# A change to a kernel

A Trainium2 kernel in raw Bass. Each change is traced through the code before it is run; then its result is given, and at the end why.

## The inputs

From the reference program:

~~~python
kernel_name = 'mk_adaln_d1_jaxref_r2_9c056e'
~~~

The reference program's inputs, by name, type and shape:

~~~text
L0_attn_x: float32 [8, 1024, 512]
L0_attn_wq: float32 [4, 512, 128]
L0_attn_wk: float32 [4, 512, 128]
L0_attn_wv: float32 [4, 512, 128]
L0_attn_wo: float32 [512, 512]
L0_ffn_W1: float32 [512, 2048]
L0_ffn_b1: float32 [2048]
L0_ffn_W2: float32 [2048, 512]
L0_ffn_b2: float32 [512]
L0_c: float32 [8, 512]
L0_wmod: float32 [512, 3072]
~~~

## The kernel

This version passes the check below. Parts that the changes do not touch are left out, as marked.

~~~python
from contextlib import ExitStack
import numpy as np
import concourse.bass as bass
from concourse import mybir
F32 = mybir.dt.float32
F32R = mybir.dt.float32r
BF16 = mybir.dt.bfloat16
ALU = mybir.AluOpType
ACT = mybir.ActivationFunctionType
AX = mybir.AxisListType
P = 128
B, T, D = 8, 1024, 512
H, DH = 4, 128
INTER = 2048
KB = D // P
NT = T // P
IB = INTER // P
ROT = DH // 2
HALF = ROT // 2
# ... lines 20 to 22 left out
CW = 512
TILES = CW // P
CHUNKS = B * T // CW
HEADS = B * H
SLOTS = 12
SA, CA, GA, SB, CB, GB, B2G = range(7)
BLOCKS = [("E", 0), ("O", 0), ("V", 0), ("S", 0), ("S", 1), ("V", 1),
          ("E", 1), ("O", 1), ("V", 2), ("S", 2), ("S", 3), ("V", 3)]
# ... lines 31 to 36 stand in the diff
LAST_SLOT = SLOTS * HEADS + LAG - 1
SUM_AT, MEAN_AT, CENTER_AT, SQUARE_AT, VAR_AT, ROW_AT = 4, 5, 6, 7, 8, 9
NORM_AT = [11, 12, 13, 14]
W_PIECES = IB // 2
W1_AT, W2_AT = [1, 2, 3, 4], [0, 2, 5, 6, 7, 8, 9]
# ... lines 42 to 49 stand in the diff
    "relu": 203, "h2T1": 3, "aT": 19, "tmp0": 171, "w2_stage": 3,
}
def p_column(i):
    return P * (i * (i + 1) // 2)
def chunk_of(c):
    g, k = divmod(c, SLOTS)
# ... lines 56 to 64 left out
def output_at(slot):
    g, k = divmod(slot, SLOTS)
    b, h = divmod(g, H)
    where = {B - 1: OUTPUT_EARLY, B: OUTPUT_LAST}.get(b, OUTPUT_AT)
    if b == 0 or (h, k) not in where:
# ... lines 70 to 77 stand in the diff
    rstd_d = nc.dram_tensor("ln2_rstd", [CHUNKS, CW], F32, kind="Internal").ap()
    with ExitStack() as ctx:
# ... lines 80 to 83 left out
        def placed(name, where, shape, dt=F32):
            return nc.alloc_sbuf_tensor_at(name, shape, dt, offset=base + int(where * KIB))
# ... lines 86 to 90 left out
        def sem(name):
            return ctx.enter_context(nc.semaphore(name))
# ... lines 93 to 120 left out
        weight_stage = placed("weight_stage", PLACE["weight_stage"], [P, 3, KB, D])
        wmod = [placed("wmod0", PLACE["wmod0"], [P, KB, 2 * D]), placed("wmod1", PLACE["wmod1"], [P, KB, 2 * D])]
        rows = [placed("mod_rows0", PLACE["rows0"], [B, 2, D]), placed("mod_rows1", PLACE["rows1"], [B, 2, D])]
        hT_hi = [placed(f"hT{j}_hi", PLACE[f"hT{j}"], [P, KB, CW], F32R) for j in range(2)]
        hT_lo = [placed(f"hT{j}_lo", PLACE[f"hT{j}"] + 8, [P, KB, CW], F32R) for j in range(2)]
        xt = placed("xt", PLACE["xt"], [P, 2, KB, CW])
        xn = placed("xn", PLACE["xn"], [P, 2, TILES, D])
# ... lines 128 to 136 stand in the diff
        probs = placed("probs", PLACE["probs"], [P, p_column(NT)])
        wo_hi = placed("wo_hi", PLACE["wo_hi"], [P, H, D], F32R)
        wo_lo = placed("wo_lo", PLACE["wo_lo"], [P, H, D], F32R)
        wo_stage = placed("wo_stage", PLACE["wo_stage"], [P, H, D])
        oT_hi = [placed(f"oT{j}_hi", PLACE[f"oT{j}"], [P, H, T], F32R) for j in range(2)]
        oT_lo = [placed(f"oT{j}_lo", PLACE[f"oT{j}"] + 16, [P, H, T], F32R) for j in range(2)]
# ... lines 143 to 181 left out
        wmod_in = [sem(f"wmod{j}_loaded") for j in range(3)]
        weights_in = [sem(f"weights{j}_loaded") for j in range(3)]
# ... lines 184 to 188 left out
        mod_turned, mod_done = sem("mod_turned"), sem("mod_columns_done")
# ... lines 190 to 193 left out
        xn_in = [sem(f"xn{j}_loaded") for j in range(2)]
        xt_in = [sem(f"xt{j}_loaded") for j in range(2)]
        mr_in = [sem(f"mean_rstd_rows{j}_loaded") for j in range(2)]
        stat_out = sem("stats_stored")
        bn_done, mv_done, eps_done, rstd_done = sem("bn_done"), sem("mv_done"), sem("eps_done"), sem("rstd_done")
        centred, scaled = sem("x_centred"), sem("x_scaled")
# ... lines 200 to 212 stand in the diff
        pT_done, pT_hi_done, pT_lo_done = sem("pT_done"), sem("pT_hi_done"), sem("pT_lo_done")
        pv_done, oT_hi_done, oT_lo_done = sem("pv_done"), sem("oT_hi_done"), sem("oT_lo_done")
        y_done, x1_done = sem("y_done"), sem("x1_done")
        res_in = [sem(f"x_res{j}_loaded") for j in range(RES)]
        x1_out = [sem(f"x1_{j}_stored") for j in range(RES)]
        w1_in = [sem(f"w1_stage{j}_loaded") for j in range(2)]
        w1_hi_made, w1_lo_made = sem("w1_hi_made"), sem("w1_lo_made")
        w2_in = [sem(f"w2_stage{j}_loaded") for j in range(4)]
        w2_hi_made, w2_lo_made = sem("w2_hi_made"), sem("w2_lo_made")
        xg_in = [sem(f"x1_group{j}_loaded") for j in range(2)]
# ... lines 223 to 233 left out
        z_done, summed = sem("z_done"), sem("out_summed")
        def three(pe, out, a_hi, a_lo, b_hi, b_lo, start, stop):
# ... lines 236 to 241 stand in the diff
            return n * 8 + [("E", 0), ("O", 0), ("S", 0), ("S", 1), ("E", 1), ("O", 1), ("S", 2), ("S", 3)].index((kind, j))
        def stored_before(index, slot, ring_size):
            return (index - slot + ring_size - 1) // ring_size
        block = ctx.enter_context(nc.Block())
        @block.sync
        def _(sp):
            def load_xn(n):
                b, c = divmod(n, 2)
                if n >= 2:
                    sp.wait_ge(bn_done, TILES * (n - 1))
# ... lines 252 to 264 left out
            def load_stats(n):
                sp.wait_ge(stat_out, 16 * TILES * (n + 1))
                if n >= 2:
                    sp.wait_ge(scaled, KB * (n - 1))
                sp.dma_start(mr[:, n % 2].rearrange("p s t -> p (s t)"),
                             stat_d[n].rearrange("s i p -> (s i p)").partition_broadcast(P)).then_inc(mr_in[n % 2], 16)
            def store_qk(n, kind, j):
# ... lines 272 to 287 stand in the diff
                    sp.wait_ge(weights_lo, 2)
                    sp.wait_ge(weights_lo_pool, 1)
                if j == 2:
                    sp.wait_ge(mod_turned, 2)
# ... lines 292 to 324 stand in the diff
                if u == 0:
                    sp.wait_ge(block_done, len(BLOCKS) * CHUNKS)
# ... lines 327 to 329 left out
            def store_x1(u):
                b, j = divmod(u, 8)
                c, m = divmod(j, KB)
# ... lines 333 to 338 stand in the diff
                             ).then_inc(w1_in[m % 2], 16)
            def load_w2(m):
                if m == 0:
                    sp.wait_ge(y_done, 8 * B)
# ... lines 343 to 346 left out
            def load_group(f):
                b, c = divmod(f, 2)
                for slot in range(RES):
                    sp.wait_ge(x1_out[slot], 16 * stored_before(8 * b + 4 * (c + 1), slot, RES))
# ... lines 351 to 380 left out
            for j in range(3):
                for kb in range(KB):
                    sp.dma_start(weight_stage[:, j, kb, :], t["wqkv"][j, kb * P:(kb + 1) * P, :]).then_inc(weights_in[j], 16)
# ... lines 384 to 386 left out
            sp.dma_start(cos[:], t["cos"]).then_inc(tables_in, 16)
            sp.dma_start(sin[:], t["sin"]).then_inc(tables_in, 16)
# ... lines 389 to 398 left out
            for n in range(CHUNKS):
                if n + 3 < CHUNKS:
                    load_xn(n + 3)
                if 0 < n and n + 1 < CHUNKS:
                    load_xt(n + 1)
# ... lines 404 to 413 stand in the diff
                store_qk(n, "E", 0)
                store_qk(n, "O", 0)
                store_qk(n, "S", 0)
                if n + 2 < CHUNKS:
                    load_stats(n + 2)
                store_qk(n, "S", 1)
# ... lines 420 to 422 left out
                store_qk(n, "O", 1)
                store_qk(n, "S", 2)
# ... lines 425 to 430 stand in the diff
                load_res(u)
            for slot in range(8, LAST_SLOT + 1):
                g, at = divmod(slot, SLOTS)
                before = output_at(slot - 1)
                if before is not None:
                    u = before[0]
# ... lines 437 to 446 stand in the diff
                    load_w1(0)
# ... lines 448 to 481 left out
        def _(pe):
# ... lines 483 to 491 left out
            def turn_modulation(j):
# ... lines 493 to 501 left out
                ins.then_inc(mod_turned, 1)
            def project(n, s):
                kind, j = BLOCKS[s]
# ... lines 505 to 512 left out
                if index >= 4:
# ... lines 514 to 522 stand in the diff
                    if kind == "V":
                        cols = slice(j * P, (j + 1) * P)
                        ins = three(pe, ring[index % 4], hi[:, kb, cols], lo[:, kb, cols], wv_hi[:, kb, :], wv_lo[:, kb, :],
                                    kb == 0, kb == KB - 1)
                    else:
                        w = WEIGHT_COLUMN[kind, j]
                        cols = slice(w * P, (w + 1) * P)
                        ins = three(pe, ring[index % 4], wqk_hi[:, kb, cols], wqk_lo[:, kb, cols], hi[:, kb, :], lo[:, kb, :],
                                    kb == 0, kb == KB - 1)
                ins.then_inc(block_done, 1)
# ... lines 533 to 539 stand in the diff
                    pe.wait_ge(masks_made, 1)
                    pe.wait_ge(mod_done, 3)
                rows_ = slice(i * P, (i + 1) * P)
                for c in range(0, (i + 1) * P, 512):
                    end = min((i + 1) * P, c + 512)
                    diagonal = end == (i + 1) * P
                    ins = three(pe, s_ps[n % 2][:, c:end], q[par][:, 0, rows_], q[par][:, 1, rows_],
# ... lines 547 to 549 left out
                ins.then_inc(scores_done, 1)
            def turn_probs(c):
                g, group, j = chunk_of(c)
                if j == 0 and group == 0:
                    pe.wait_ge(norm_done, NT * g + 4)
                if j == 0 and group == 1:
                    pe.wait_ge(norm_done, NT * g + 7)
                    pe.wait_ge(last_norm_done, g + 1)
                if j == 4 and group == 1:
                    pe.wait_ge(norm_done, NT * g + 8)
                if c >= 2:
                    pe.wait_ge(pT_lo_done, c - 1)
                for i in range(max(j, 4 * group), 4 * group + 4):
                    col = p_column(i) + j * P
                    o = (i - 4 * group) * P
                    ins = pe.transpose(pT_ps[c % 2][:, o:o + P], probs[:, col:col + P], ident[:])
                ins.then_inc(pT_done, 1)
            def attend(c):
# ... lines 568 to 574 stand in the diff
                    used = outputs_before(SLOTS * g + LAG + (0 if group == 0 else 4))
# ... lines 576 to 578 left out
                c0 = max(0, j - 4 * group) * P
                three(pe, o_ps[1 - group][:, c0:], v[g % 2][:, j, 0, :], v[g % 2][:, j, 1, :],
                      pT_hi[:, c % 2, c0:], pT_lo[:, c % 2, c0:], j == 0, j == 4 * group + 3).then_inc(pv_done, 1)
            def output(u, where):
                b, j = divmod(u, 8)
                c, m = divmod(j, KB)
                if u == 0:
                    pe.wait_ge(wo_lo_made, H)
                pe.wait_ge(oT_lo_done, max(2 * (H * b + H - 1) + c + 1, where["groups"]))
# ... lines 588 to 594 left out
            def statistics(f, out, made, done):
                pe.wait_ge(made, f + 1)
                pe.matmul(out, mean_of[:], tmp(f)["hi"][:], start=True, stop=False)
                pe.matmul(out, mean_of[:], tmp(f)["lo"][:], start=False, stop=True).then_inc(done, 1)
# ... lines 599 to 625 left out
            def filler(slot):
# ... lines 627 to 630 left out
                if unit:
                    g, at = divmod(slot, SLOTS)
# ... lines 633 to 636 left out
            for n in range(CHUNKS):
                for s in range(len(BLOCKS)):
# ... lines 639 to 641 left out
                    if n in (2, 5) and s == 1:
# ... lines 643 to 650 stand in the diff
                if c + 1 < SLOTS * HEADS:
# ... lines 652 to 655 left out
                if slot == LAST_SLOT - 10:
                    pe.wait_ge(exp_done, NT * HEADS)
# ... lines 658 to 676 left out
        def _(act):
            def modulation(j):
                act.wait_ge(mod_multiplied, j + 1)
                if j > 1:
                    act.wait_ge(mod_turned, j)
                act.activation(rows[j > 0][:].rearrange("b r d -> b (r d)"), mod_ps[0:B, :], ACT.Copy).then_inc(mod_copied, 1)
            def weights_high(j):
                hi = wv_hi[:] if j == 2 else wqk_hi[:, :, j * D:(j + 1) * D]
                act.wait_ge(weights_in[j], 16 * KB)
                act.activation(hi, weight_stage[:, j], ACT.Copy, scale=1.0 / DH if j == 0 else 1.0).then_inc(weights_hi, 1)
            def normalised(n, kb):
                b = n // 2
                index = n * KB + kb
                if kb == 0 and n >= 2:
                    act.wait_ge(block_done, len(BLOCKS) * (n - 1))
# ... lines 692 to 694 left out
                act.activation(xt[:, n % 2, kb, :], xt[:, n % 2, kb, :], ACT.Identity, scale=column(CA, kb, b),
# ... lines 696 to 725 stand in the diff
            def exps(g, i):
                n, par = g * NT + i, g % 2
                width = (i + 1) * P
                act.wait_ge(max_done, n + 1)
                if n == 0:
                    act.wait_ge(hT_lo_done, KB * CHUNKS)
                    act.wait_ge(block_done, len(BLOCKS) * (CHUNKS - 1))
                if g > 0:
                    act.wait_ge(pT_done, SLOTS * (g - 1) + (i if i < 4 else 4 + i) + 1)
                if g > 1 and i == 0:
                    act.wait_ge(inv_done, NT * (g - 1))
                act.activation(probs[:, p_column(i):p_column(i + 1)], s_ps[n % 2][:, 0:width], ACT.Exp,
                               bias=neg_max[:, par, i:i + 1], accum_out=row_sum[:, par, i:i + 1]).then_inc(exp_done, 1)
            def turned_high(c):
                g, group, j = chunk_of(c)
                c0 = max(0, j - 4 * group) * P
                act.wait_ge(pT_done, c + 1)
                if c >= 2:
                    act.wait_ge(pv_done, c - 1)
                act.activation(pT_hi[:, c % 2, c0:], pT_ps[c % 2][:, c0:], ACT.Copy).then_inc(pT_hi_done, 1)
            def attended_high(c):
                g, group, j = chunk_of(c)
                b, h = divmod(g, H)
                if j != 4 * group + 3:
                    return
# ... lines 751 to 759 stand in the diff
                c = slot - LAG
                if 0 <= c + 1 < SLOTS * HEADS:
                    turned_high(c + 1)
                found = scores_at(slot - 1)
                if found:
# ... lines 765 to 770 stand in the diff
                    act.wait_ge(pair_sum, 2 * (f + 1))
# ... lines 772 to 777 left out
            def variance_row(f):
                act.wait_ge(var_done, f + 1)
                act.activation(tmp(f)["row"][:], var_ps[0:1, :], ACT.Copy).then_inc(row_done, 1)
            def normalised2(f, m):
# ... lines 782 to 784 left out
                if index == 0:
                    act.wait_ge(pv_done, SLOTS * (HEADS - 1))
# ... lines 787 to 789 left out
                act.activation(h2T_hi[f % 2][:, m, :], xc[:, m, :], ACT.Copy).then_inc(h2T_hi_done, 1)
            def w1_high(m):
                if m == 0:
                    act.wait_ge(y_done, 8 * (B - 1))
                act.wait_ge(w1_in[m % 2], 16 * (m // 2 + 1))
                act.activation(w1_hi[:, 2 * m:2 * m + 2], w1_stage[:, m % 2], ACT.Copy).then_inc(w1_hi_made, 1)
            def w2_high(m):
                act.wait_ge(w2_in[m % 4], 16 * (m // 4 + 1))
                act.activation(w2_hi[:, 2 * m:2 * m + 2], w2_stage[:, m % 4], ACT.Copy).then_inc(w2_hi_made, 1)
# ... lines 799 to 808 left out
            act.activation(mean_of[:], mask[:], ACT.Copy).then_inc(mean_made, 1)
# ... lines 810 to 813 left out
                normalised(0, kb)
# ... lines 815 to 825 stand in the diff
                        slot_work(s - 4)
                if n in (1, 4):
                    modulation(1 if n == 1 else 2)
            for slot in range(8, LAST_SLOT + 1):
# ... lines 830 to 832 left out
                if slot == LAST_SLOT - 12:
                    act.wait_ge(pair_sum, 2)
                    act.activation(tmp(0)["hi"][:], tmp(0)["sum"][:], ACT.Copy).then_inc(sum_hi, 1)
# ... lines 836 to 841 left out
                if slot == LAST_SLOT - 6:
                    act.wait_ge(square_steps, 2)
                    act.activation(tmp(0)["hi"][:], tmp(0)["sum"][:], ACT.Copy).then_inc(square_hi, 1)
# ... lines 845 to 874 left out
        def _(dve):
# ... lines 876 to 881 left out
            def modulation(j):
                dve.wait_ge(mod_turned, j + 1)
                raw = mod_cols_ps[:, 0:2 * KB * B].rearrange("p (r m b) -> p r m b", r=2, m=KB)
                first, second = 2 * j, 2 * j + 1
# ... lines 886 to 916 left out
            def centre(n, kb):
# ... lines 918 to 921 left out
                dve.tensor_tensor(x, x, mr[:, n % 2, 0, :], ALU.subtract).then_inc(centred, 1)
            def hT_low(n, kb):
                dve.wait_ge(hT_hi_done, n * KB + kb + 1)
                dve.tensor_tensor(hT_lo[n % 2][:, kb, :], xt[:, n % 2, kb, :], hT_hi[n % 2][:, kb, :].bitcast(F32),
                                  ALU.subtract).then_inc(hT_lo_done, 1)
            def block_low(n, s):
                kind, j = BLOCKS[s]
                index = n * len(BLOCKS) + s
                ps = ring[index % 4]
                cols = slice(n % 2 * CW, (n % 2 + 1) * CW)
                if kind == "E":
                    if n == 0 and j == 0:
                        dve.wait_ge(tables_in, 32)
                    if n > 0 or j > 0:
                        dve.wait_ge(rotated_done, n * 4 + 2 * j)
                    dve.wait_ge(block_done, index + 1)
                    dve.tensor_tensor(products[:, 0, :], ps, cos[:, cols], ALU.mult)
                    dve.tensor_tensor(products[:, 1, :], ps, sin[:, cols], ALU.mult)
                elif kind == "O":
# ... lines 941 to 956 stand in the diff
                dve.tensor_reduce(neg_max[:, g % 2, i:i + 1], s_ps[n % 2][:, 0:(i + 1) * P], AX.X, ALU.max,
                                  negate=True).then_inc(max_done, 1)
            def inverse(g, i):
                dve.wait_ge(exp_done, g * NT + i + 1)
                if g > 1 and i == 0:
                    dve.wait_ge(norm_done, NT * (g - 1))
                dve.reciprocal(inv_sum[:, g % 2, i:i + 1], row_sum[:, g % 2, i:i + 1]).then_inc(inv_done, 1)
                if i == NT - 1:
                    dve.wait_ge(inv_done, NT * (g + 1))
                    p = probs[:, p_column(i):p_column(i) + CW]
                    dve.tensor_scalar(p, p, inv_sum[:, g % 2, i:i + 1], None, ALU.mult).then_inc(last_norm_done, 1)
            def turned_low(c):
                g, group, j = chunk_of(c)
                c0 = max(0, j - 4 * group) * P
                dve.wait_ge(pT_hi_done, c + 1)
                dve.tensor_tensor(pT_lo[:, c % 2, c0:], pT_ps[c % 2][:, c0:], pT_hi[:, c % 2, c0:].bitcast(F32),
                                  ALU.subtract).then_inc(pT_lo_done, 1)
            def attended_low(c):
                g, group, j = chunk_of(c)
# ... lines 976 to 978 left out
                dve.wait_ge(oT_hi_done, 2 * g + group + 1)
                cols = slice(group * CW, (group + 1) * CW)
                dve.tensor_tensor(oT_lo[b % 2][:, h, cols], o_ps[1 - group], oT_hi[b % 2][:, h, cols].bitcast(F32),
                                  ALU.subtract).then_inc(oT_lo_done, 1)
            def residual(u, bank_):
# ... lines 984 to 987 left out
                dve.scalar_tensor_tensor(out=res[:, u % RES, :], in0=o_ps[bank_], scalar=column(GA, m, b),
                                         in1=res[:, u % RES, :], op0=ALU.mult, op1=ALU.add).then_inc(x1_done, 1)
            def slot_work(slot):
# ... lines 991 to 1000 left out
                if unit:
# ... lines 1002 to 1007 stand in the diff
                if f > 1:
                    dve.wait_ge(row_out, 16 * f)
                dve.tensor_tensor(tmp(f)["sum"][:], x[:, 0, :], x[:, 1, :], ALU.add).then_inc(pair_sum, 1)
                dve.wait_ge(pair_sum, 2 * f + 1)
                dve.wait_ge(pair_sum_pool, f + 1)
                dve.tensor_tensor(tmp(f)["sum"][:], tmp(f)["sum"][:], tmp(f)["s0"][:], ALU.add).then_inc(pair_sum, 1)
# ... lines 1014 to 1016 left out
            def centre2(f):
# ... lines 1018 to 1020 left out
                else:
                    dve.wait_ge(pv_done, SLOTS * (HEADS - 1))
                for m in range(KB):
                    dve.tensor_tensor(xc[:, m, :], xg[:, f % 2, m, :], mean_ps, ALU.subtract).then_inc(centred2, 1)
            def square_sums(f):
                s0, s1, total = tmp(f)["s0"], tmp(f)["s1"], tmp(f)["sum"]
                dve.wait_ge(square_done, 2 * (f + 1))
                dve.tensor_tensor(s0[:], s0[:], s1[:], ALU.add).then_inc(square_steps, 1)
# ... lines 1029 to 1054 left out
            def finish(f):
                b = f // 2
                for m in range(KB):
                    dve.wait_ge(z_done, f * KB + m + 1)
                    dve.wait_ge(biased, f * KB + m + 1)
                    dve.scalar_tensor_tensor(out=xg[:, f % 2, m, :], in0=z_ps[m], scalar=column(GB, m, b),
                                             in1=xg[:, f % 2, m, :], op0=ALU.mult, op1=ALU.add).then_inc(summed, 1)
            dve.wait_ge(silu_exp, 1)
            dve.tensor_scalar(e_cols[:], e_cols[:], 1.0, None, ALU.add).then_inc(silu_steps, 1)
# ... lines 1064 to 1076 left out
            for i in range(TILES):
# ... lines 1078 to 1081 left out
            dve.tensor_copy(ident16[:], ident[:])
            dve.tensor_copy(mask16[:], mask[:]).then_inc(masks_made, 1)
# ... lines 1084 to 1089 stand in the diff
                        centre(n + 1, s - 4)
                    if n + 1 < CHUNKS and 7 <= s <= 10:
# ... lines 1092 to 1131 left out
        def _(pool):
            def deviation(n):
                pool.wait_ge(mv_done, TILES * (n + 1))
                var = mv[:, n % 2, :, 1]
                pool.tensor_scalar(var, var, EPS, None, ALU.add).then_inc(eps_done, 1)
                pool.wait_ge(eps_done, n + 1)
                pool.tensor_tensor(var, var, minus_half[:], ALU.pow).then_inc(rstd_done, 1)
            def scale(n, kb):
                pool.wait_ge(centred, n * KB + kb + 1)
                x = xt[:, n % 2, kb, :]
# ... lines 1142 to 1157 stand in the diff
                pool.tensor_scalar(p, p, inv_sum[:, g % 2, i:i + 1], None, ALU.mult).then_inc(norm_done, 1)
            def slot_work(slot):
# ... lines 1160 to 1165 stand in the diff
                                   w1_stage[:, m % 2].rearrange("p i k c -> p (i k c)"),
                                   w1_hi[:, 2 * m:2 * m + 2].rearrange("p i k c -> p (i k c)").bitcast(F32),
                                   ALU.subtract).then_inc(w1_lo_made, 1)
            def pair(f):
                pool.wait_ge(xg_in[f % 2], 16 * (f // 2 + 1))
                pool.tensor_tensor(tmp(f)["s0"][:], xg[:, f % 2, 2, :], xg[:, f % 2, 3, :], ALU.add).then_inc(pair_sum_pool, 1)
            def square_pair(f):
                pool.wait_ge(square_done, 2 * f + 1)
                pool.wait_ge(mean_done, f + 1)
                pool.tensor_tensor(tmp(f)["sum"][:], tmp(f)["s0"][:], tmp(f)["s1"][:], ALU.add).then_inc(square_sum, 1)
            def bias(f, m):
# ... lines 1177 to 1179 left out
                pool.tensor_scalar(x, x, column(B2G, m, b), 1.0, ALU.add, ALU.mult).then_inc(biased, 1)
            def deviation2(f):
                pool.wait_ge(cols_in, 16 * (f + 1))
                pool.tensor_scalar(var_cols[:], var_cols[:], EPS, None, ALU.add).then_inc(eps2_done, 1)
# ... lines 1184 to 1196 left out
            pool.tensor_tensor(wv_lo[:].rearrange("p k d -> p (k d)"), weight_stage[:, 2].rearrange("p k d -> p (k d)"),
                               wv_hi[:].rearrange("p k d -> p (k d)").bitcast(F32), ALU.subtract).then_inc(weights_lo_pool, 1)
            deviation(1)
            for n in range(CHUNKS):
# ... lines 1201 to 1216 stand in the diff
                slot_work(slot)
                if slot in WO_AT:
                    h = WO_AT.index(slot)
                    pool.wait_ge(wo_hi_made, h + 1)
                    pool.tensor_tensor(wo_lo[:, h, :], wo_stage[:, h, :], wo_hi[:, h, :].bitcast(F32), ALU.subtract
# ... lines 1222 to 1224 left out
                if slot == LAST_SLOT - 9:
                    pool.wait_ge(scores_done, NT * HEADS)
# ... lines 1227 to 1281 left out
~~~

## The check

Each version is built for the chip and then run in the instruction-level simulator with its race detector on. The run must end, and the outputs must be finite and agree with the reference within bounds. A version can fail by a data race, a semaphore race, a deadlock, NaN or inf, wrong values, a read of memory that it has not written, or a refusal by the build. The simulator fills memory that was never written with NaN and refuses most reads of bytes that still belong to an earlier tile.

## Change 1, to the kernel above

~~~diff
--- before.py
+++ after.py
@@ -31,6 +31,7 @@
 WEIGHT_COLUMN = {("E", 0): 0, ("O", 0): 1, ("S", 0): 2, ("S", 1): 3,
                  ("E", 1): 4, ("O", 1): 5, ("S", 2): 6, ("S", 3): 7}
 QK_STAGES, V_STAGES, RES = 6, 3, 3
+Q_SPLIT, K_SPLIT, V_SPLIT = 1, 4, 10
 SCORE_SLOT = [-2, -1, 1, 2, 4, 5, 7, 8]
 LAG = 9
 WO_AT = [15, 18, 27, 30]
@@ -42,8 +43,8 @@
 KIB = 1024
 PLACE = {
     "wqk_hi": 3, "wqk_lo": 19, "wv_hi": 35, "wv_lo": 43, "hT1": 51, "hT0": 67,
-    "xt": 83, "xn": 99, "mr": 115, "cos": 123, "sin": 127, "products": 131, "rotated": 139,
-    "qk_stage": 143, "v_stage": 167, "weight_stage": 179, "wmod0": 143, "rows0": 159, "wmod1": 179, "rows1": 195,
+    "xt": 83, "xn": 99, "mr": 115, "cos": 123, "sin": 127, "products": 131, "first": 161, "later": 73, "later_v": 123,
+    "qk_stage": 143, "v_stage": 155, "weight_stage": 179, "wmod0": 143, "rows0": 159, "wmod1": 179, "rows1": 195,
     "q0": 179, "k0": 187, "v0": 195, "q1": 99, "k1": 107, "v1": 3, "probs": 81, "wo_hi": 11, "wo_lo": 19,
     "oT0": 27, "oT1": 131, "pT": 59, "res": 67, "w1_stage": 73, "wo_stage": 115,
     "w1_hi": 27, "w2_lo": 59, "tmp": 91, "w1_lo": 99, "w2_hi": 131, "xg": 163, "h2T0": 179, "xc": 195,
@@ -70,8 +71,8 @@
         return None
     return 8 * (b - 1) + where.index((h, k)), 0 if k == 0 else 1
 def build(nc, t, outT):
-    qk_d = nc.dram_tensor("qk_rows", [B, 8, P, 2, T], F32, kind="Internal").ap()
-    v_d = nc.dram_tensor("v_rows", [B, NT, P, 2, H * DH], F32, kind="Internal").ap()
+    qk_d = nc.dram_tensor("qk_rows", [B, 8, P, T], F32, kind="Internal").ap()
+    v_d = nc.dram_tensor("v_rows", [B, H, P, NT, DH], F32, kind="Internal").ap()
     x1T = nc.dram_tensor("x1T", [B, D, T], F32, kind="Internal").ap()
     stat_d = nc.dram_tensor("ln_stats", [CHUNKS, 2, TILES, P], F32, kind="Internal").ap()
     var_d = nc.dram_tensor("ln2_var", [CHUNKS, CW], F32, kind="Internal").ap()
@@ -128,9 +129,12 @@
         mr = placed("mean_rstd_rows", PLACE["mr"], [P, 2, 2, CW])
         cos, sin = placed("cos", PLACE["cos"], [P, T]), placed("sin", PLACE["sin"], [P, T])
         products = placed("rope_products", PLACE["products"], [P, 4, CW])
-        rot = placed("rotated", PLACE["rotated"], [P, 2, CW])
-        qk_stage = placed("qk_stage", PLACE["qk_stage"], [P, QK_STAGES, 2, CW], F32R)
-        v_stage = placed("v_stage", PLACE["v_stage"], [P, V_STAGES, 2, CW], F32R)
+        qk_stage = placed("qk_stage", PLACE["qk_stage"], [P, QK_STAGES, CW])
+        v_stage = placed("v_stage", PLACE["v_stage"], [P, V_STAGES, CW])
+        q_first, k_first = placed("q_first", PLACE["first"], [P, T]), placed("k_first", PLACE["first"] + 4, [P, T])
+        v_first = placed("v_first", PLACE["first"] + 8, [P, NT, DH])
+        q_later, k_later = placed("q_later", PLACE["later"], [P, T]), placed("k_later", PLACE["later"] + 4, [P, T])
+        v_later = placed("v_later", PLACE["later_v"], [P, NT, DH])
         q = [placed(f"q{j}", PLACE[f"q{j}"], [P, 2, T], F32R) for j in range(2)]
         k = [placed(f"k{j}", PLACE[f"k{j}"], [P, 2, T], F32R) for j in range(2)]
         v = [placed(f"v{j}", PLACE[f"v{j}"], [P, NT, 2, DH], F32R) for j in range(2)]
@@ -200,13 +204,12 @@
         h_done, hT_hi_done, hT_lo_done = sem("h_done"), sem("hT_hi_done"), sem("hT_lo_done")
         block_done = sem("projection_block_done")
         products_done, rotated_done = sem("rope_products_done"), sem("rotated_done")
-        rot_hi_done, rot_lo_done = sem("rotated_hi_done"), sem("rotated_lo_done")
-        skip_hi_done, skip_lo_done = sem("skip_hi_done"), sem("skip_lo_done")
-        v_hi_done, v_lo_done = sem("v_hi_done"), sem("v_lo_done")
+        skip_done, v_done = sem("skip_copied"), sem("v_copied")
         qk_out = [sem(f"qk_stage{j}_stored") for j in range(QK_STAGES)]
         v_out = [sem(f"v_stage{j}_stored") for j in range(V_STAGES)]
-        qk_in = [sem(f"qk{j}_loaded") for j in range(2)]
-        v_in = [sem(f"v{j}_loaded") for j in range(2)]
+        q_in, k_in, v_in = sem("q_loaded"), sem("k_loaded"), sem("v_loaded")
+        q_hi_made, k_hi_made, v_hi_made = sem("q_hi_made"), sem("k_hi_made"), sem("v_hi_made")
+        q_lo_made, k_lo_made, v_lo_made = sem("q_lo_made"), sem("k_lo_made"), sem("v_lo_made")
         wo_in, wo_hi_made, wo_lo_made = sem("wo_loaded"), sem("wo_hi_made"), sem("wo_lo_made")
         scores_done, max_done, exp_done = sem("scores_done"), sem("max_done"), sem("exp_done")
         inv_done, norm_done, last_norm_done = sem("inv_done"), sem("probs_normalised"), sem("last_probs_normalised")
@@ -236,6 +239,12 @@
             pe.matmul(out, a_hi, b_hi, start=start, stop=False)
             pe.matmul(out, a_hi, b_lo, start=False, stop=False)
             return pe.matmul(out, a_lo, b_hi, start=False, stop=stop)
+        def q_f32(g):
+            return q_first if g < 2 else q_later
+        def k_f32(g):
+            return k_first if g < 2 else k_later
+        def v_f32(g):
+            return v_first if g < 1 else v_later
         def column(r, m, b):
             return mod[:, r, m, b:b + 1]
         def qk_index(n, kind, j):
@@ -272,16 +281,17 @@
                 b, c = divmod(n, 2)
                 index = qk_index(n, kind, j)
                 if kind == "S":
-                    sp.wait_ge(skip_lo_done, n * 4 + j + 1)
+                    sp.wait_ge(skip_done, n * 4 + j + 1)
                 else:
-                    sp.wait_ge(rot_lo_done, n * 4 + 2 * j + (kind == "O") + 1)
-                sp.dma_start(qk_d[b, WEIGHT_COLUMN[kind, j], :, :, c * CW:(c + 1) * CW],
-                             qk_stage[:, index % QK_STAGES].bitcast(F32)).then_inc(qk_out[index % QK_STAGES], 16)
+                    sp.wait_ge(rotated_done, n * 4 + 2 * j + (kind == "O") + 1)
+                sp.dma_start(qk_d[b, WEIGHT_COLUMN[kind, j], :, c * CW:(c + 1) * CW], qk_stage[:, index % QK_STAGES, :]
+                             ).then_inc(qk_out[index % QK_STAGES], 16)
             def store_v(n, j):
                 b, c = divmod(n, 2)
                 index = n * TILES + j
-                sp.wait_ge(v_lo_done, index + 1)
-                sp.dma_start(v_d[b, c * TILES + j], v_stage[:, index % V_STAGES].bitcast(F32)
+                sp.wait_ge(v_done, index + 1)
+                sp.dma_start(v_d[b, :, :, c * TILES + j, :].rearrange("h p d -> p h d"),
+                             v_stage[:, index % V_STAGES, :].rearrange("p (h d) -> p h d", h=H)
                              ).then_inc(v_out[index % V_STAGES], 16)
             def load_wmod(j):
                 if j == 1:
@@ -292,33 +302,35 @@
                 for kb in range(KB):
                     sp.dma_start(wmod[j > 0][:, kb, :], t["wmod"][kb * P:(kb + 1) * P, 2 * j * D:2 * (j + 1) * D]
                                  ).then_inc(wmod_in[j], 16)
-            def load_qk(g):
-                b, h = divmod(g, H)
-                if g == 0:
-                    sp.wait_ge(mod_turned, 3)
-                elif g == 1:
-                    sp.wait_ge(bn_done, TILES * CHUNKS)
-                else:
-                    sp.wait_ge(scores_done, NT * (g - 1))
+            def stored_qk(b):
                 for slot in range(QK_STAGES):
                     sp.wait_ge(qk_out[slot], 16 * stored_before(8 * 2 * (b + 1), slot, QK_STAGES))
-                for tile, first in ((q[g % 2], 0), (k[g % 2], 4)):
-                    skip = slice(h % 2 * ROT, (h % 2 + 1) * ROT)
-                    sp.dma_start(tile[0:HALF].bitcast(F32), qk_d[b, first, h * HALF:(h + 1) * HALF]).then_inc(qk_in[g % 2], 16)
-                    sp.dma_start(tile[HALF:ROT].bitcast(F32), qk_d[b, first + 1, h * HALF:(h + 1) * HALF]
-                                 ).then_inc(qk_in[g % 2], 16)
-                    sp.dma_start(tile[ROT:P].bitcast(F32), qk_d[b, first + 2 + h // 2, skip]).then_inc(qk_in[g % 2], 16)
+            def load_rows(tile, first, b, h, loaded):
+                skip = slice(h % 2 * ROT, (h % 2 + 1) * ROT)
+                sp.dma_start(tile[0:HALF], qk_d[b, first, h * HALF:(h + 1) * HALF]).then_inc(loaded, 16)
+                sp.dma_start(tile[HALF:ROT], qk_d[b, first + 1, h * HALF:(h + 1) * HALF]).then_inc(loaded, 16)
+                sp.dma_start(tile[ROT:P], qk_d[b, first + 2 + h // 2, skip]).then_inc(loaded, 16)
+            def load_q(g):
+                b, h = divmod(g, H)
+                if g > 0:
+                    sp.wait_ge(q_lo_made, g)
+                stored_qk(b)
+                load_rows(q_f32(g), 0, b, h, q_in)
+            def load_k(g):
+                b, h = divmod(g, H)
+                if g > 0:
+                    sp.wait_ge(k_lo_made, g)
+                stored_qk(b)
+                load_rows(k_f32(g), 4, b, h, k_in)
             def load_v(g):
                 b, h = divmod(g, H)
+                if g > 0:
+                    sp.wait_ge(v_lo_made, g)
                 if g == 1:
-                    sp.wait_ge(block_done, len(BLOCKS) * CHUNKS)
-                if g >= 2:
-                    sp.wait_ge(pv_done, SLOTS * (g - 1))
+                    sp.wait_ge(products_done, 2 * CHUNKS)
                 for slot in range(V_STAGES):
                     sp.wait_ge(v_out[slot], 16 * stored_before(NT * (b + 1), slot, V_STAGES))
-                for s in range(2):
-                    sp.dma_start(v[g % 2][:, :, s, :].bitcast(F32),
-                                 v_d[b, :, :, s, h * DH:(h + 1) * DH].rearrange("j p d -> p j d")).then_inc(v_in[g % 2], 16)
+                sp.dma_start(v_f32(g)[:], v_d[b, h]).then_inc(v_in, 16)
             def load_res(u):
                 b, j = divmod(u, 8)
                 c, m = divmod(j, KB)
@@ -333,6 +345,9 @@
                 sp.wait_ge(x1_done, u + 1)
                 sp.dma_start(x1T[b, m * P:(m + 1) * P, c * CW:(c + 1) * CW], res[:, u % RES]).then_inc(x1_out[u % RES], 16)
             def load_w1(m):
+                if m == 0:
+                    sp.wait_ge(q_lo_made, HEADS)
+                    sp.wait_ge(k_lo_made, HEADS)
                 if m >= 2:
                     sp.wait_ge(w1_lo_made, m - 1)
                 sp.dma_start(w1_stage[:, m % 2], t["W1"][2 * m:2 * m + 2].rearrange("i p k c -> p i k c")
@@ -404,10 +419,12 @@
                 if n == 3:
                     load_wmod(2)
                 if n == CHUNKS - 4:
-                    load_qk(0)
+                    load_q(0)
+                    load_k(0)
                     load_v(0)
                 if n == CHUNKS - 1:
-                    load_qk(1)
+                    load_q(1)
+                    load_k(1)
                 store_v(n, 0)
                 if n + 2 < CHUNKS:
                     store_stats(n + 2)
@@ -425,6 +442,7 @@
                 store_qk(n, "S", 3)
                 store_v(n, 3)
             load_v(1)
+            load_q(2)
             for h in range(H):
                 sp.dma_start(wo_stage[:, h, :], t["wo"][h * P:(h + 1) * P, :]).then_inc(wo_in, 16)
             for u in range(RES):
@@ -437,10 +455,12 @@
                     store_x1(u)
                     if u + RES < 8 * B:
                         load_res(u + RES)
-                if at == 8 and 2 <= g + 1 < HEADS:
+                if at == Q_SPLIT + 4 and g + 2 < HEADS:
+                    load_q(g + 2)
+                if at == K_SPLIT + 4 and g + 2 < HEADS:
+                    load_k(g + 2)
+                if at == 2 and g + 1 < HEADS:
                     load_v(g + 1)
-                if at == 9 and g + 2 < HEADS:
-                    load_qk(g + 2)
                 if slot == LAST_SLOT - 24:
                     load_group(0)
                 if slot == LAST_SLOT - 16:
@@ -514,9 +534,9 @@
                     m, s4 = divmod(index - 4, len(BLOCKS))
                     kind4, j4 = BLOCKS[s4]
                     if kind4 == "V":
-                        pe.wait_ge(v_lo_done, m * TILES + j4 + 1)
+                        pe.wait_ge(v_done, m * TILES + j4 + 1)
                     elif kind4 == "S":
-                        pe.wait_ge(skip_lo_done, m * 4 + j4 + 1)
+                        pe.wait_ge(skip_done, m * 4 + j4 + 1)
                     else:
                         pe.wait_ge(products_done, m * 2 + j4 + 1)
                 for kb in range(KB):
@@ -533,7 +553,8 @@
             def scores(g, i):
                 n, par = g * NT + i, g % 2
                 if i == 0:
-                    pe.wait_ge(qk_in[par], 96 * (g // 2 + 1))
+                    pe.wait_ge(q_lo_made, g + 1)
+                    pe.wait_ge(k_lo_made, g + 1)
                 if n >= 2:
                     pe.wait_ge(exp_done, n - 1)
                 if n == 0:
@@ -568,7 +589,7 @@
                 g, group, j = chunk_of(c)
                 if j == 0:
                     if group == 0:
-                        pe.wait_ge(v_in[g % 2], 32 * (g // 2 + 1))
+                        pe.wait_ge(v_lo_made, g + 1)
                     gamma = 2 * g + group
                     if gamma >= 2:
                         pe.wait_ge(oT_lo_done, gamma - 1)
@@ -643,8 +664,8 @@
                         turn_modulation(1 if n == 2 else 2)
                 if n in (1, 4):
                     modulation(1 if n == 1 else 2)
-            pe.wait_ge(v_lo_done, TILES * CHUNKS)
-            pe.wait_ge(skip_lo_done, 4 * CHUNKS)
+            pe.wait_ge(v_done, TILES * CHUNKS)
+            pe.wait_ge(skip_done, 4 * CHUNKS)
             pe.wait_ge(products_done, 2 * CHUNKS)
             for slot in range(8, LAST_SLOT + 1):
                 c = slot - LAG
@@ -696,30 +717,44 @@
                                bias=column(SA, kb, b)).then_inc(h_done, 1)
                 act.wait_ge(h_done, index + 1)
                 act.activation(hT_hi[n % 2][:, kb, :], xt[:, n % 2, kb, :], ACT.Copy).then_inc(hT_hi_done, 1)
-            def stage_free(n, kind, j):
-                index = qk_index(n, kind, j)
-                if index >= QK_STAGES:
-                    act.wait_ge(qk_out[index % QK_STAGES], 16 * (index // QK_STAGES))
-                return qk_stage[:, index % QK_STAGES, 0, :]
-            def rotated_high(n, j):
-                for e, kind in enumerate("EO"):
-                    out = stage_free(n, kind, j)
-                    act.wait_ge(rotated_done, n * 4 + 2 * j + e + 1)
-                    act.activation(out, rot[:, e, :], ACT.Copy).then_inc(rot_hi_done, 1)
-            def block_high(n, s):
+            def block_copied(n, s):
                 kind, j = BLOCKS[s]
                 index = n * len(BLOCKS) + s
                 if kind == "S":
-                    out, done = stage_free(n, kind, j), skip_hi_done
+                    store = qk_index(n, kind, j)
+                    out, done = qk_stage[:, store % QK_STAGES, :], skip_done
+                    if store >= QK_STAGES:
+                        act.wait_ge(qk_out[store % QK_STAGES], 16 * (store // QK_STAGES))
                 elif kind == "V":
                     store = n * TILES + j
-                    out, done = v_stage[:, store % V_STAGES, 0, :], v_hi_done
+                    out, done = v_stage[:, store % V_STAGES, :], v_done
                     if store >= V_STAGES:
                         act.wait_ge(v_out[store % V_STAGES], 16 * (store // V_STAGES))
                 else:
                     return
                 act.wait_ge(block_done, index + 1)
                 act.activation(out, ring[index % 4], ACT.Copy).then_inc(done, 1)
+            def q_high(g):
+                act.wait_ge(q_in, 48 * (g + 1))
+                if g == 0:
+                    act.wait_ge(mod_turned, 3)
+                if g == 1:
+                    act.wait_ge(bn_done, TILES * CHUNKS)
+                if g >= 2:
+                    act.wait_ge(scores_done, NT * (g - 1))
+                act.activation(q[g % 2][:, 0, :], q_f32(g)[:], ACT.Copy).then_inc(q_hi_made, 1)
+            def k_high(g):
+                act.wait_ge(k_in, 48 * (g + 1))
+                if g >= 2:
+                    act.wait_ge(scores_done, NT * (g - 1))
+                act.activation(k[g % 2][:, 0, :], k_f32(g)[:], ACT.Copy).then_inc(k_hi_made, 1)
+            def v_high(g):
+                act.wait_ge(v_in, 16 * (g + 1))
+                if g == 1:
+                    act.wait_ge(block_done, len(BLOCKS) * CHUNKS)
+                if g >= 2:
+                    act.wait_ge(pv_done, SLOTS * (g - 1))
+                act.activation(v[g % 2][:, :, 0, :], v_f32(g)[:], ACT.Copy).then_inc(v_hi_made, 1)
             def wo_high(h):
                 act.wait_ge(wo_in, 16 * H)
                 act.activation(wo_hi[:, h, :], wo_stage[:, h, :], ACT.Copy).then_inc(wo_hi_made, 1)
@@ -751,9 +786,11 @@
                 act.wait_ge(pv_done, c + 1)
                 if b >= 2 and h == 0:
                     act.wait_ge(y_done, 8 * (b - 1))
-                if g == 0 or (g == 4 and group == 0):
+                if g == 4 and group == 0:
                     for slot in range(QK_STAGES):
                         act.wait_ge(qk_out[slot], 16 * stored_before(8 * CHUNKS, slot, QK_STAGES))
+                    for slot in range(V_STAGES):
+                        act.wait_ge(v_out[slot], 16 * stored_before(NT * B, slot, V_STAGES))
                 act.activation(oT_hi[b % 2][:, h, group * CW:(group + 1) * CW], o_ps[1 - group], ACT.Copy
                                ).then_inc(oT_hi_done, 1)
             def slot_work(slot):
@@ -765,6 +802,14 @@
                     exps(*found)
                 if c >= 0:
                     attended_high(c)
+                g, at = divmod(slot, SLOTS)
+                if g + 1 < HEADS and slot >= 0:
+                    if at == Q_SPLIT:
+                        q_high(g + 1)
+                    if at == K_SPLIT:
+                        k_high(g + 1)
+                    if at == V_SPLIT:
+                        v_high(g + 1)
             def squares(f, half):
                 act.wait_ge(centred2, KB * f + 2 * half + 2)
                 if half == 0:
@@ -815,11 +860,13 @@
             weights_high(2)
             for n in range(CHUNKS):
                 for s in range(len(BLOCKS)):
-                    block_high(n, s)
-                    if s == 3:
-                        rotated_high(n, 0)
-                    if s == 9:
-                        rotated_high(n, 1)
+                    block_copied(n, s)
+                    if n == CHUNKS - 2 and s == 1:
+                        q_high(0)
+                    if n == CHUNKS - 2 and s == 4:
+                        k_high(0)
+                    if n == CHUNKS - 2 and s == 10:
+                        v_high(0)
                     if n + 1 < CHUNKS and 5 <= s <= 8:
                         normalised(n + 1, s - 5)
                     if n == CHUNKS - 1:
@@ -941,16 +988,10 @@
                     dve.wait_ge(block_done, index + 1)
                     dve.tensor_tensor(products[:, 2, :], ps, sin[:, cols], ALU.mult)
                     dve.tensor_tensor(products[:, 3, :], ps, cos[:, cols], ALU.mult).then_inc(products_done, 1)
-                elif kind == "S":
-                    slot = qk_index(n, kind, j) % QK_STAGES
-                    dve.wait_ge(skip_hi_done, n * 4 + j + 1)
-                    dve.tensor_tensor(qk_stage[:, slot, 1, :], ps, qk_stage[:, slot, 0, :].bitcast(F32), ALU.subtract
-                                      ).then_inc(skip_lo_done, 1)
-                else:
-                    slot = (n * TILES + j) % V_STAGES
-                    dve.wait_ge(v_hi_done, n * TILES + j + 1)
-                    dve.tensor_tensor(v_stage[:, slot, 1, :], ps, v_stage[:, slot, 0, :].bitcast(F32), ALU.subtract
-                                      ).then_inc(v_lo_done, 1)
+            def v_low(g):
+                dve.wait_ge(v_hi_made, g + 1)
+                dve.tensor_tensor(v[g % 2][:, :, 1, :], v_f32(g)[:], v[g % 2][:, :, 0, :].bitcast(F32), ALU.subtract
+                                  ).then_inc(v_lo_made, 1)
             def maxima(g, i):
                 n = g * NT + i
                 dve.wait_ge(scores_done, n + 1)
@@ -1002,6 +1043,9 @@
                     residual(*unit)
                 if c >= 0:
                     attended_low(c)
+                g, at = divmod(slot, SLOTS)
+                if at == V_SPLIT and 0 <= g < HEADS - 1:
+                    v_low(g + 1)
             def sums(f):
                 dve.wait_ge(xg_in[f % 2], 16 * (f // 2 + 1))
                 x = xg[:, f % 2]
@@ -1084,6 +1128,8 @@
             for n in range(CHUNKS):
                 for s in range(len(BLOCKS)):
                     block_low(n, s)
+                    if n == CHUNKS - 2 and s == 10:
+                        v_low(0)
                     if n + 2 < CHUNKS and s < 4:
                         statistics(n + 2, s)
                     if n + 1 < CHUNKS and 4 <= s <= 7:
@@ -1142,16 +1188,20 @@
                 pool.tensor_tensor(x, x, mr[:, n % 2, 1, :], ALU.mult).then_inc(scaled, 1)
             def rotate(n, j):
                 pool.wait_ge(products_done, n * 2 + j + 1)
-                if n > 0 or j > 0:
-                    pool.wait_ge(rot_lo_done, n * 4 + 2 * j)
-                pool.tensor_tensor(rot[:, 0, :], products[:, 0, :], products[:, 2, :], ALU.subtract).then_inc(rotated_done, 1)
-                pool.tensor_tensor(rot[:, 1, :], products[:, 1, :], products[:, 3, :], ALU.add).then_inc(rotated_done, 1)
-            def rotated_low(n, j):
                 for e, kind in enumerate("EO"):
-                    slot = qk_index(n, kind, j) % QK_STAGES
-                    pool.wait_ge(rot_hi_done, n * 4 + 2 * j + e + 1)
-                    pool.tensor_tensor(qk_stage[:, slot, 1, :], rot[:, e, :], qk_stage[:, slot, 0, :].bitcast(F32),
-                                       ALU.subtract).then_inc(rot_lo_done, 1)
+                    index = qk_index(n, kind, j)
+                    if index >= QK_STAGES:
+                        pool.wait_ge(qk_out[index % QK_STAGES], 16 * (index // QK_STAGES))
+                    pool.tensor_tensor(qk_stage[:, index % QK_STAGES, :], products[:, e, :], products[:, 2 + e, :],
+                                       ALU.subtract if e == 0 else ALU.add).then_inc(rotated_done, 1)
+            def q_low(g):
+                pool.wait_ge(q_hi_made, g + 1)
+                pool.tensor_tensor(q[g % 2][:, 1, :], q_f32(g)[:], q[g % 2][:, 0, :].bitcast(F32), ALU.subtract
+                                   ).then_inc(q_lo_made, 1)
+            def k_low(g):
+                pool.wait_ge(k_hi_made, g + 1)
+                pool.tensor_tensor(k[g % 2][:, 1, :], k_f32(g)[:], k[g % 2][:, 0, :].bitcast(F32), ALU.subtract
+                                   ).then_inc(k_lo_made, 1)
             def normalise(g, i):
                 pool.wait_ge(inv_done, NT * g + i + 1)
                 p = probs[:, p_column(i) + (CW if i == NT - 1 else 0):p_column(i + 1)]
@@ -1160,6 +1210,11 @@
                 found = scores_at(slot - 1)
                 if found:
                     normalise(*found)
+                g, at = divmod(slot, SLOTS)
+                if at == Q_SPLIT and 0 <= g < HEADS - 1:
+                    q_low(g + 1)
+                if at == K_SPLIT and 0 <= g < HEADS - 1:
+                    k_low(g + 1)
             def w1_low(m):
                 pool.wait_ge(w1_hi_made, m + 1)
                 pool.tensor_tensor(w1_lo[:, 2 * m:2 * m + 2].rearrange("p i k c -> p (i k c)"),
@@ -1201,16 +1256,16 @@
                 for s in range(len(BLOCKS)):
                     if s == 2:
                         rotate(n, 0)
-                    if s == 3:
-                        rotated_low(n, 0)
+                    if n == CHUNKS - 2 and s == 3:
+                        q_low(0)
+                    if n == CHUNKS - 2 and s == 6:
+                        k_low(0)
                     if s == 4 and n + 2 < CHUNKS:
                         deviation(n + 2)
                     if n + 1 < CHUNKS and 4 <= s <= 7:
                         scale(n + 1, s - 4)
                     if s == 8:
                         rotate(n, 1)
-                    if s == 9:
-                        rotated_low(n, 1)
                     if n == CHUNKS - 1:
                         slot_work(s - 4)
             for slot in range(8, LAST_SLOT + 1):
~~~

### Trace

1. Hunks in order.
- `Q_SPLIT, K_SPLIT, V_SPLIT = 1, 4, 10` is added.
- PLACE drops "rotated", adds "first" 161, "later" 73, "later_v" 123, and moves "v_stage" to 155.
- `qk_d` becomes [B,8,P,T] and `v_d` becomes [B,H,P,NT,DH], both unsplit.
- The stages become plain F32. New tiles are q/k/v `_first` and `_later`.
- Semaphores: the rot/skip/v hi-lo pairs and `qk_in` go. `skip_done`, `v_done`, `q_in`, `k_in`, one `v_in` and six hi/lo made ones arrive.
- SP: stores wait on new names, loads are split into q, k, v, and `load_w1(0)` gains waits.
- PE: the ring, score and attend waits change.
- ACT: `block_copied`, `q_high`, `k_high`, `v_high`; the guard in `attended_high` changes.
- DVE: the low halves of S and V go, `v_low` is added.
- Pool: `rotate` writes `qk_stage` directly, `q_low` and `k_low` are added.

2. Map in KiB. qk_stage is 6*2 = 12: 143-155. v_stage is 3*2 = 6: 155-161. q_first is 161-165, k_first 165-169, v_first 8*128*4 bytes = 4: 169-173. q_later is 73-77, k_later 77-81, v_later 123-127. Overlaps needing an order: wmod0 143-159 and rows0 159-163 (stages, q_first), hT0 67-83 and w1_stage 73-81 (later), cos 123-127 and w1_lo 99-131 (v_later), oT1 131-163 (stages, q_first), xg 163-179 (first).

3. Do the stages overwrite wmod0 or rows0 early? ACT writes the V and S stages after `block_done`, and Pool after `products_done`, which follows `block_done`. Chunk 0's blocks need hT, whose scale and bias are the modulation columns, hence the first turn. That chain orders both.

4. Stage reuse by Pool: E0, O0, S0, S1, E1, O1, S2, S3 have indices 8n to 8n+7. For n=1, E0 has index 8, slot 2, and waits `qk_out[2]` 16, the store of index 2 (S0 of chunk 0). E1 is 12, slot 0, wait 32, the store of index 6 (S2). ACT's S2 in chunk n waits for E0 of the same chunk, index 8n; Pool made that at s=2 and SP stores it early. No circular wait.

5. Products: E waits `rotated_done` n*4+2*j. Pool now increments it on each `qk_stage` write, 2 per call, so (n=1, j=0) waits 4, exactly both calls of chunk 0. E = p0-p2 and O = p1+p3 as before.

6. Ring reuse: a V block was read by ACT and DVE, now by ACT alone. `pe.wait_ge(v_done, m * TILES + j4 + 1)` and the `skip_done` line match the order in which ACT copies, and E/O keep `products_done`. No second reader of the bank remains.

7. Data layout: store_v views [P, H, DH] against `v_d[b, :, :, c*TILES+j, :]` turned to p h d. The load takes `v_d[b, h]`, [P, NT, DH], the shape of v_first. The rows of q are still h*HALF in E and O, and `first+2+h//2` for the skip half. T columns split at c*CW. The values are equal to the former ones.

8. First loads, SP at n=12: `stored_qk(0)` asks for stores of chunks 0 and 1, all issued. `load_v(0)` asks for 8 tiles over 3 slots. ACT `q_high(0)` at n=14, s=1 waits `q_in` 48, and `mod_turned` 3 frees 179-203 of wmod1 and rows1. The weight_stage readers were waited on by load_wmod before wmod1 arrived, so v0 at 195-203 is ordered too.

9. Is n=14 able to stall? Pool `q_low(0)` at s=3 needs ACT s=1. Pool `k_low(0)` at s=6 needs ACT s=4, which needs `block_done` 173, whose ring wait is on block (14,0): products from DVE s=1. DVE `v_low(0)` at s=10 needs ACT s=10, so block (14,10); its ring wait is (14,6), products at DVE s=7. None of these blocks needs hT of chunk 15. It moves.

10. n=15: `load_q(1)` waits `q_lo_made` 1 and `load_k(1)` waits `k_lo_made` 1, both made in n=14. ACT `q_high(1)` runs at slot 1 (s=5), waits `q_in` 96 and `bn_done` 64, then writes q1 over xn. `k_high(1)` has no bn wait, but ACT has already passed it at slot 1. Scores (1,0) come at slot 10. Ordered.

11. q_later over hT0: `load_q(2)` waits `q_lo_made` 2. ACT made its high half after passing `block_done` 15*12+5, so PE has ended chunk 14, the last reader of hT0. `load_k(2)` at slot 8 is later still. For g=3, load_q is at slot 17, and `q_low(2)` at slot 13. For g=31, load_q is at slot 353, load_k at 356, load_v at 362, before their users at 361, 364 and 370.

12. Negative slots: slot -2 gives g=-1, at=10. ACT has `slot >= 0`, and DVE and Pool have `0 <= g`. No stray call. Slots 384 and up fail g < 31.

13. v_later over cos: `sp.wait_ge(products_done, 2 * CHUNKS)` closes it. wo_stage over mr formerly followed a `block_done` wait; products of the last chunk imply its hT, hence `scaled` and `centred`, so that remains ordered. load_res keeps its own `block_done` wait.

14. v destinations: `v_high(1)` writes 3-11 over wqk_hi after `block_done` 192. `v_high(g+1)` at slot 12g+10 waits `pv_done` 12g; the last such attend is PE slot 12g+8. Similarly `q_high(g+1)` waits `scores_done` 8g, finished at slot 12g-4. PE then waits for the low halves, which follow the high ones.

15. Does `attended_high` lose a needed guard at g=0? oT0 is 27-59, over weights and hT1; no stage lies there, and `pv_done` follows all of PE's projections. For g=4, oT1 covers both stages, and the waits cover 128 qk stores and 64 v stores. Its 161-163 part is q_first, last read by `q_low(1)`. DVE writes oT1_lo long after maxima of head 1, whose scores waited `q_lo_made` 2. Closed.

16. `load_w1(0)` waits for 32 q and k lows. Could SP sit there before issuing load_q(31)? The printed context puts the call just after `slot == LAST_SLOT - 16`, slot 376, with the intervening lines left out. Slot 376 follows 353 and 356. w1_lo reaches v_later at piece 6. Pool waits `scores_done` 256 at slot 383, though whether that wait precedes every w1_low stands in left-out lines. Score (31,7) needs exp and max of (31,5), issued on DVE after `v_low(31)` at slot 370. xg over the first tiles: SP itself waited `q_lo_made` 2, `k_lo_made` 2 and `v_lo_made` 1.

17. Semaphores: `q_in` gets 48 a head, and the next head's DMAs wait for the low half, which followed 48*(g+1). `v_in` gets 16 in the same way. No wait can be filled by a later DMA.

18. Operands: ACT Copy F32 to F32R, and DVE and Pool subtract in SBUF with an F32R output, all shapes [P,1024] or [P,8,128], all starting at partition 0. No PSUM operand goes to Pool, which the Trainium skill forbids on its PSUM page.

19. Weighing: no fault was found. Left-out lines could still hold an old name or another tile in 73-81 or 123-127. The riskiest new access is the load into q_later over hT0, closed by `sp.wait_ge(q_lo_made, g)` with ACT's earlier `block_done` waits. The forecast is a pass.

Verdict before the run: it passes the check (chance of passing: 84 in 100).

### Result

The version passed the check. It also gave the right result on a Trainium2 chip.

## Why change 1 passed

A near version failed with a data race:

~~~text
RaceCondition: Single-core race (core 0)
WRITE(w1_stage_115) without proper synchronization with prior op READ(q_later_93) which is Pool instruction #477, but this WRITE is only synchronized with Pool instructions through #473. The current op is SDMA packets on HWDGE queue of SP (qSPDynamicHW) engines 0,1,2,3,4,5,6,7,8,9,10,11,12,13,14,15 (#682 on engine 0).
Prior Instruction I-27231 :  PL TensorTensor wait:S[q_hi_made]>=32 out=[dt.float32r@q1_97_set+1024:[[2048, 128], [1, 1024]]] in=[dt.float32@q_later_93_set:[[1024, 128], [1, 1024]], dt.float32@q1_97_set:[[2048, 128], [1, 1024]]] op=AluOpType.subtract  update:S[q_lo_made]++1
[cut]
~~~

From that version to this one:

~~~diff
--- before.py
+++ after.py
@@ -346,4 +346,7 @@
                 sp.dma_start(x1T[b, m * P:(m + 1) * P, c * CW:(c + 1) * CW], res[:, u % RES]).then_inc(x1_out[u % RES], 16)
             def load_w1(m):
+                if m == 0:
+                    sp.wait_ge(q_lo_made, HEADS)
+                    sp.wait_ge(k_lo_made, HEADS)
                 if m >= 2:
                     sp.wait_ge(w1_lo_made, m - 1)
~~~

The easiest place to break is 73 to 81 KiB. `q_later` takes 73 to 77 and `k_later` 77 to 81, and `w1_stage` ("w1_stage": 73, two 4 KiB slots) covers the same bytes. `load_w1(0)` is issued at slot LAST_SLOT - 16 = 376, while Pool runs `q_low(31)` at slot 361 and `k_low(31)` at 364. Slot numbers order nothing between the SP queue and Pool, so only a semaphore does. The last `load_q(31)` and `load_k(31)` wait for counts of 31, which leaves the final reads uncovered.

`sp.wait_ge(q_lo_made, HEADS)` and `sp.wait_ge(k_lo_made, HEADS)` wait for 32 and cover them. The near version lacks exactly these lines, and its message names the pair: WRITE of `w1_stage_115` against READ of `q_later_93`, a Pool subtract that waits `q_hi_made`>=32. That is `q_low(31)`. SP was synchronised only through Pool #473, the read is #477. The `k_later` pair has the same shape, but the message does not name it.

The deciding rule, from the code and the message: bytes that one engine has read and another reuses under another name need a wait that covers their last reader. The passing version was also right on the chip; the near version on a chip is not run.

The trace in hindsight. Step 16 comes nearest: it takes up the new waits, but only asks whether SP could hang there. Step 2 lists `w1_stage` over "later", yet no step says that the count 32 orders the last reads before that load, and step 19 names another access as riskiest.

False in step 16: "with the intervening lines left out". The hunk's context ends at `if slot == LAST_SLOT - 16:` and `load_w1(0)` is the very next line.

Two numbers are also off, without effect on the verdict. In step 8, `wmod1` and `rows1` take 179 to 199, not 179 to 203: `rows1` is [B, 2, D], 4 KiB, and of these earlier tiles it is `weight_stage` that reaches 203. In step 11, the ACT copy of block (15, 5) waits for `block_done` 186, since `act.wait_ge(block_done, index + 1)` adds one to index 15*12+5.

Step 2's overlap list also omits `w2_lo` (59 to 91) over the later tiles, `w2_hi` (131 to 163) over the stages and the start of `q_first`, and "tmp0" (from 171) over `v_first`. Steps 16 and 19 left doubts on unseen lines; the pass settles for the simulator that no race remains in 73 to 81 or 123 to 127.

To carry over. When a change puts a repeatedly loaded buffer in bytes that a later tile reuses, check that the later tile's first load waits for the count of the buffer's last reader, not only for the count its last refill needed.
